# A change to a kernel

A Trainium2 kernel in raw Bass. Each change is traced through the code before it is run; then its result is given, and at the end why.

## The inputs

From the reference program:

~~~python
kernel_name = 'mk_dlrm_tower_d1_rec_r8_b3b4ac'
~~~

The reference program's inputs, by name, type and shape:

~~~text
dense_ctx: float32 [512, 16]
ids: int32 [512, 40]
tbl_0: float32 [1000, 32]
tbl_1: float32 [125000, 32]
tbl_2: float32 [1250, 32]
tbl_3: float32 [1000, 32]
tbl_4: float32 [12500, 32]
tbl_5: float32 [1000, 32]
tbl_6: float32 [125000, 32]
tbl_7: float32 [12500, 32]
tbl_8: float32 [1250, 32]
tbl_9: float32 [125000, 32]
tbl_10: float32 [1250, 32]
tbl_11: float32 [1250, 32]
tbl_12: float32 [1250, 32]
tbl_13: float32 [1000, 32]
tbl_14: float32 [1000, 32]
tbl_15: float32 [12500, 32]
tbl_16: float32 [1250, 32]
tbl_17: float32 [1250, 32]
tbl_18: float32 [1250, 32]
tbl_19: float32 [1250, 32]
tbl_20: float32 [1250, 32]
tbl_21: float32 [12500, 32]
tbl_22: float32 [1250, 32]
tbl_23: float32 [12500, 32]
tbl_24: float32 [1250, 32]
tbl_25: float32 [1000, 32]
tbl_26: float32 [1250, 32]
tbl_27: float32 [1000, 32]
tbl_28: float32 [12500, 32]
tbl_29: float32 [1250, 32]
tbl_30: float32 [125000, 32]
tbl_31: float32 [125000, 32]
tbl_32: float32 [12500, 32]
tbl_33: float32 [1250, 32]
tbl_34: float32 [1250, 32]
tbl_35: float32 [1000, 32]
tbl_36: float32 [1250, 32]
tbl_37: float32 [1000, 32]
tbl_38: float32 [12500, 32]
tbl_39: float32 [1250, 32]
W_top1: float32 [32, 512]
b_top1: float32 [512]
W_top2: float32 [512, 256]
b_top2: float32 [256]
W_top3: float32 [256, 1]
L0_rec_W: float32 [780, 32, 32]
L0_rec_dense_w: float32 [780, 16]
L0_rec_dense_b: float32 [16]
L0_rec_gamma: float32 [16]
L0_rec_beta: float32 [16]
~~~

## The kernel

This version passes the check below.

~~~python
import numpy as np
import concourse.bass as bass
from concourse import mybir
from contextlib import ExitStack
B, F, E, D = 512, 40, 32, 16
CTX = 16
N1, N2 = 512, 256
LN_EPS = 0.001
P = 128
BT = B // P
R = P // E
G = F // R
ROWS_OF = [sum(range(1, j + 1)) for j in range(G)]
NBR = G * (G + 1) // 2
HALVES = 2
BH = B // HALVES
TH = BH // P
CR = 4
NC = -(-NBR // CR)
RAW = 4
PRODS = 3
LAG = 2
RING = 6
XT = 4
HIGH_BITS = 0xFFFFF000
def build(nc, ids, tables, w_nat, w_dense, dense_b, gamma, beta, ctx_in, w1, b1, w2, b2, w3,
          ident_in, sel_in, out):
    fp32, f32r, i32, u32 = mybir.dt.float32, mybir.dt.float32r, mybir.dt.int32, mybir.dt.uint32
    ALU, ACT, AX = mybir.AluOpType, mybir.ActivationFunctionType, mybir.AxisListType
    with ExitStack() as ctx:
        def sb(name, shape, dt=fp32):
            return ctx.enter_context(nc.sbuf_tensor(name, shape, dt))
        def pb(name, shape, dt=fp32):
            return ctx.enter_context(nc.psum_tensor(name, shape, dt))
        def sem(name):
            return ctx.enter_context(nc.semaphore(name))
        w_stack = sb("w_stack", [P, R, NBR, P], f32r)
        x_stack = sb("x_stack", [P, G, R, BH], f32r)
        xT = sb("xT", [P, XT, BH])
        emb = sb("emb", [P, RING, TH, R, E])
        emb_high = sb("emb_high", [P, TH, R, E])
        emb_parts = sb("emb_parts", [P, TH, R, 2, E], f32r)
        wd_sb = sb("wd_sb", [P, NBR * R, D])
        prod = sb("prod", [P, PRODS, R, BH])
        ids_sb = sb("ids_sb", [P, F, BT], i32)
        ident_r = sb("ident_r", [P, P], f32r)
        spread = sb("spread", [P, 4 * R + 2, E], f32r)
        ident_raw = emb_high[:].rearrange("p t r e -> p (t r e)")[:, 0:P]
        ident = ident_r[:].bitcast(fp32)
        early = sb("early", [P, (RAW + 2) * CR * P])
        w_raw = early[:, 0:RAW * CR * P].rearrange("p (u c) -> p u c", u=RAW)
        w_high = early[:, RAW * CR * P:].rearrange("p (u c) -> p u c", u=2)
        w_parts = x_stack[:, G - 2:G].rearrange("p j q b -> p (j q b)").rearrange("p (s u c) -> p s u c", s=2, u=2)
        w_high_r, w_low_r = w_parts[:, 0], w_parts[:, 1]
        w2_sb = early[:, 0:N1 // P * N2].rearrange("p (k n) -> p k n", n=N2)
        a1 = early[:, N1 // P * N2:N1 // P * (N2 + BH)].rearrange("p (k b) -> p k b", b=BH)
        a2 = early[:, N1 // P * (N2 + BH):N1 // P * (N2 + BH) + N2 // P * BH].rearrange("p (k b) -> p k b", b=BH)
        hT = early[:, 5 * CR * P:5 * CR * P + BH]
        catT = early[0:D + CTX, 5 * CR * P + BH:5 * CR * P + 2 * BH]
        y_sb = early[2 * E:2 * E + 1, 5 * CR * P + BH:5 * CR * P + 2 * BH]
        w1_sb = sb("w1_sb", [D + CTX, N1])
        sel = sb("sel", [P, D])
        db_sb = sb("db_sb", [P, 1])
        gcol = sb("gcol", [D + CTX, 1])
        bcol = sb("bcol", [D + CTX, 1])
        b1_sb = sb("b1_sb", [P, N1 // P])
        b2_sb = sb("b2_sb", [P, N2 // P])
        w3_sb = sb("w3_sb", [P, N2 // P])
        h_sb = sb("h_sb", [P, TH, D])
        sq = sb("sq", [P, TH, D])
        var = sb("var", [P, TH])
        std = sb("std", [P, TH])
        rstd = sb("rstd", [P, TH])
        eps = sb("eps", [P, 1])
        cat = sb("cat", [P, BT, D + CTX])
        t_ps = [pb(f"t_ps{i}", [P, R, BH]) for i in range(2)]
        hT_ps = pb("hT_ps", [P, HALVES, BH])
        x_ps = [pb(f"x_ps{i}", [P, 2, BH]) for i in range(2)]
        top_ps = pb("top_ps", [P, BH])
        ids_in = sem("ids_in")
        gathered = [sem(f"gathered{g}") for g in range(HALVES * G)]
        w_in = [sem(f"w_in{i}") for i in range(RAW)]
        w_high_ready = sem("w_high_ready")
        w_split = sem("w_split")
        w_high_kept = sem("w_high_kept")
        w_spread = sem("w_spread")
        w_kept = {e: sem(f"w_kept_{e}") for e in ("act", "dve")}
        ident_kept = sem("ident_kept")
        ident_in_sb = sem("ident_in_sb")
        consts_in = sem("consts_in")
        top_in = sem("top_in")
        memset_done = sem("memset_done")
        high_ready = sem("high_ready")
        x_split = sem("x_split")
        high_kept = sem("high_kept")
        filled = sem("filled")
        kept = sem("kept")
        t_ready = sem("t_ready")
        prod_ready = sem("prod_ready")
        summed = sem("summed")
        h_copied = sem("h_copied")
        centred_ready = sem("centred_ready")
        ln = sem("ln")
        var_ready = sem("var_ready")
        std_ready = sem("std_ready")
        cat_ready = sem("cat_ready")
        cat_turned = sem("cat_turned")
        catT_ready = sem("catT_ready")
        l1_ready = sem("l1_ready")
        a1_ready = sem("a1_ready")
        l2_ready = sem("l2_ready")
        a2_ready = sem("a2_ready")
        y_ready = sem("y_ready")
        y_kept = sem("y_kept")
        stored = sem("stored")
        block = ctx.enter_context(nc.Block())
        NG = HALVES * G
        NS = HALVES * NBR
        FILLS = 2
        ORDER = [(half, J, I) for half in range(HALVES) for J in range(G) for I in range(J + 1)]
        FIRST = [ORDER.index((g // G, g % G, 0)) for g in range(NG)]
        LAST = [ORDER.index((g // G, g % G, g % G)) for g in range(NG)]
        HALF_END = [LAST[G - 1], LAST[NG - 1]]
        AHEAD = 3
        SPLIT_AT, FILL_AT = {}, {}
        for g in range(AHEAD, NG):
            lead = min(5, g % G - 3) if g >= G + 3 else 5
            SPLIT_AT[g] = max(FIRST[g] - lead, FILL_AT[g - 1][1] if g > AHEAD else 0)
            FILL_AT[g] = [min(SPLIT_AT[g] + 1 + k, FIRST[g]) for k in range(FILLS)]
        def split_after_chunk(c):
            return [g for g in range(AHEAD) if c == 4 * (g + 1)]
        def fill_after_chunk(c):
            return [g for g in range(AHEAD) if c == min(4 * (g + 1) + 1, NC - 1)]
        def split_before(s):
            return [g for g in range(AHEAD, NG) if s == SPLIT_AT[g]]
        def fill_before(s, k):
            return [g for g in range(AHEAD, NG) if s == FILL_AT[g][k]]
        KEPT = 5
        def chunk_rows(c):
            return min(CR, NBR - c * CR)
        def copier(c, q):
            return "act" if q < 2 or (q == 2 and c % 2 == 0) else "dve"
        def copied(engine, c, q):
            return sum(copier(*x) == engine for x in ((d, p) for d in range(c + 1) for p in range(R)) if x <= (c, q))
        def w_bank(q):
            return t_ps[q // 2][:, 2 * (q % 2):2 * (q % 2) + 2, :].rearrange("p a b -> p (a b)")
        def keep_spread(c, engine, copy):
            for q in range(R):
                if copier(c, q) == engine:
                    cols = chunk_rows(c) * P
                    copy(w_stack[:, q, c * CR:c * CR + chunk_rows(c), :].rearrange("p k c -> p (k c)"),
                         w_bank(q)[:, 0:cols], R * c + q + 1)
        CONSTS = 16 * R
        TOP = 16 * 10
        def blocks(I, J):
            return R if I < J else R - 1
        LN = 3
        L1, L2 = N1 // P, N2 // P
        PIECES = ([("sums",), ("center",), ("variance",), ("scale",), ("turn",)] + [("layer1", c) for c in range(L1)] +
                  [("layer2", c, k) for c in range(L2) for k in range(L1)] + [("layer3",)])
        TOP_FROM = 1
        def pieces_after(s):
            n = s - HALF_END[0] - LAG - TOP_FROM
            return [PIECES[0]] if s == HALF_END[0] + LAG else [PIECES[n]] if 0 < n < len(PIECES) else []
        def layer_bank(half, layer, c):
            if half < HALVES - 1:
                return top_ps[:]
            return t_ps[c // 2][:, 2 * (c % 2), :] if layer == 1 else x_ps[c][:, 0, :]
        @block.sync
        def _(sp):
            sp.dma_start(ids_sb[:], ids).then_inc(ids_in, 16)
            sp.dma_start(ident_raw, ident_in).then_inc(ident_in_sb, 16)
            for c in range(NC):
                if c >= RAW:
                    sp.wait_ge(w_split, c - RAW + 1)
                sp.dma_start(w_raw[:, c % RAW, 0:chunk_rows(c) * P],
                             w_nat[:, c * CR * P:(c * CR + chunk_rows(c)) * P]).then_inc(w_in[c % RAW], 16)
            for j in range(R):
                sp.dma_start(wd_sb[j * E:(j + 1) * E].rearrange("p k d -> p (k d)"),
                             w_dense[j:j + 1, :].to_broadcast([E, NBR * R * D])).then_inc(consts_in, 16)
            sp.wait_ge(memset_done, 1)
            sp.wait_ge(w_split, NC)
            for dst, src in ((sel[:], sel_in), (db_sb[0:D], dense_b), (gcol[0:D], gamma),
                             (bcol[0:D], beta), (w1_sb[:], w1), (b1_sb[:], b1),
                             (w2_sb, w2.rearrange("(k p) n -> p k n", p=P)), (b2_sb[:], b2),
                             (w3_sb[:], w3),
                             (cat[:, :, D:], ctx_in.rearrange("(t p) c -> p t c", p=P))):
                sp.dma_start(dst, src).then_inc(top_in, 16)
            for half in range(HALVES):
                sp.wait_ge(y_kept, half + 1)
                sp.dma_start(out[:, half * BH:(half + 1) * BH], y_sb).then_inc(stored, 16)
            sp.wait_ge(stored, 16 * HALVES)
        @block.gpsimd
        def _(pool):
            pool.wait_ge(ids_in, 16)
            for g in range(NG):
                half, J = divmod(g, G)
                if g >= RING:
                    pool.wait_ge(x_split, g - RING + 1)
                    pool.wait_ge(filled, FILLS * (g - RING + 1))
                for t in range(TH):
                    for r in range(R):
                        f = J * R + r
                        pool.indirect_dma_start(
                            emb[:, g % RING, t, r, :], None, tables[f],
                            bass.IndirectOffsetOnAxis(ap=ids_sb[:, f, half * TH + t:half * TH + t + 1], axis=0),
                        ).then_inc(gathered[g], 16)
        @block.scalar
        def _(act):
            def keep_high(g):
                act.wait_ge(high_ready, g + 1)
                if g >= 1:
                    act.wait_ge(filled, FILLS * g)
                act.activation(emb_parts[:, :, :, 0, :], emb_high[:], ACT.Copy).then_inc(high_kept, 1)
            def keep_parts(g):
                act.wait_ge(filled, FILLS * g + 1)
                for u in range(2):
                    for place in range(2):
                        act.activation(x_stack[place * 2 * E:(place + 1) * 2 * E, g % G, u::2, :],
                                       x_ps[0][u * 2 * E:(u + 1) * 2 * E], ACT.Copy).then_inc(kept, 1)
            def keep_xT(g):
                act.wait_ge(filled, FILLS * g + 2)
                if g >= XT:
                    act.wait_ge(prod_ready, LAST[g - XT] + 1)
                act.activation(xT[:, g % XT, :], x_ps[1][:, 0, :], ACT.Copy).then_inc(kept, 1)
            def top(half, piece, c=0, k=0):
                if piece == "variance":
                    act.wait_ge(var_ready, half + 1)
                    act.activation(std[:], var[:], ACT.Sqrt, bias=eps[:], scale=1.0 / D).then_inc(std_ready, 1)
                if piece == "turn":
                    act.wait_ge(cat_turned, half + 1)
                    if half == 0:
                        act.wait_ge(top_in, TOP)
                    act.activation(catT, top_ps[0:D + CTX, :], ACT.Identity, bias=bcol[:],
                                   scale=gcol[:]).then_inc(catT_ready, 1)
                if piece == "layer1":
                    act.wait_ge(l1_ready, L1 * half + c + 1)
                    act.activation(a1[:, c, :], layer_bank(half, 1, c), ACT.Relu, bias=b1_sb[:, c:c + 1]).then_inc(a1_ready, 1)
                if piece == "layer2" and k == L1 - 1:
                    act.wait_ge(l2_ready, L2 * half + c + 1)
                    act.activation(a2[:, c, :], layer_bank(half, 2, c), ACT.Relu, bias=b2_sb[:, c:c + 1]).then_inc(a2_ready, 1)
                if piece == "layer3":
                    act.wait_ge(y_ready, half + 1)
                    if half == 1:
                        act.wait_ge(stored, 16)
                    act.activation(y_sb, top_ps[0:1, :], ACT.Copy).then_inc(y_kept, 1)
            act.wait_ge(memset_done, 1)
            act.activation(std[:, 0:1], eps[:], ACT.Sqrt)
            act.wait_ge(ident_in_sb, 16)
            act.activation(ident_r[:], ident_raw, ACT.Copy).then_inc(ident_kept, 1)
            for q in range(R):
                rows = slice(q * E, (q + 1) * E)
                act.activation(spread[rows, 4 * q + 2:4 * q + 4, :], ident_raw[rows, rows].unsqueeze(1).to_broadcast([E, 2, E]),
                               ACT.Copy).then_inc(ident_kept, 1)
            def keep_w_high(c):
                act.wait_ge(w_high_ready, c + 1)
                if c >= 2:
                    act.wait_ge(w_spread, R * (c - 1))
                cols = slice(0, chunk_rows(c) * P)
                act.activation(w_high_r[:, c % 2, cols], w_high[:, c % 2, cols], ACT.Copy).then_inc(w_high_kept, 1)
            def copy_w(dst, src, spread_count):
                act.wait_ge(w_spread, spread_count)
                act.activation(dst, src, ACT.Copy).then_inc(w_kept["act"], 1)
            keep_w_high(0)
            for c in range(NC):
                if c + 1 < NC:
                    keep_w_high(c + 1)
                keep_spread(c, "act", copy_w)
                for g in fill_after_chunk(c):
                    keep_parts(g)
                    keep_xT(g)
                for g in split_after_chunk(c):
                    keep_high(g)
            for s in range(NS):
                for g in split_before(s):
                    keep_high(g)
                for g in fill_before(s, 0):
                    keep_parts(g)
                for g in fill_before(s, 1):
                    keep_xT(g)
                for piece in pieces_after(s):
                    top(0, *piece)
            for piece in PIECES:
                top(1, *piece)
        @block.vector
        def _(dve):
            def split_chunk(c):
                cols = slice(0, chunk_rows(c) * P)
                dve.wait_ge(w_in[c % RAW], 16 * (c // RAW + 1))
                if c >= 2:
                    dve.wait_ge(w_high_kept, c - 1)
                    dve.wait_ge(w_split, c - 1)
                dve.tensor_scalar(w_high[:, c % 2, cols].bitcast(u32), w_raw[:, c % RAW, cols].bitcast(u32),
                                  HIGH_BITS, None, ALU.bitwise_and).then_inc(w_high_ready, 1)
                dve.wait_ge(w_high_ready, c + 1)
                if c >= 2:
                    dve.wait_ge(w_spread, R * (c - 1))
                dve.tensor_tensor(w_low_r[:, c % 2, cols], w_raw[:, c % RAW, cols], w_high[:, c % 2, cols],
                                  ALU.subtract).then_inc(w_split, 1)
            def copy_w(dst, src, spread_count):
                dve.wait_ge(w_spread, spread_count)
                dve.tensor_copy(dst, src).then_inc(w_kept["dve"], 1)
            def split_group(g):
                dve.wait_ge(gathered[g], 16 * R * TH)
                if g >= 1:
                    dve.wait_ge(high_kept, g)
                    dve.wait_ge(x_split, g)
                if g >= 1:
                    dve.wait_ge(filled, FILLS * g)
                x = emb[:, g % RING].rearrange("p t r e -> p (t r) e")
                high = emb_high[:].rearrange("p t r e -> p (t r) e")
                parts = emb_parts[:].rearrange("p t r s e -> p (t r) s e")
                dve.tensor_scalar(high.bitcast(u32), x.bitcast(u32), HIGH_BITS, None,
                                  ALU.bitwise_and).then_inc(high_ready, 1)
                dve.wait_ge(high_ready, g + 1)
                dve.tensor_tensor(parts[:, :, 1, :], x, high, ALU.subtract).then_inc(x_split, 1)
            def top(half, piece, c=0, k=0):
                if piece == "sums":
                    dve.wait_ge(summed, HALF_END[half] + 1)
                    if half == 0:
                        dve.wait_ge(top_in, TOP)
                    dve.tensor_scalar(hT, hT_ps[:, half, :], db_sb[:], None, ALU.add).then_inc(h_copied, 1)
                if piece == "variance":
                    centred = top_ps[:, 0:TH * D].rearrange("p (t d) -> p t d", d=D)
                    dve.wait_ge(centred_ready, half + 1)
                    dve.tensor_copy(h_sb[:], centred).then_inc(ln, 1)
                    dve.wait_ge(ln, LN * half + 1)
                    dve.tensor_tensor(sq[:], h_sb[:], h_sb[:], ALU.mult).then_inc(ln, 1)
                    dve.wait_ge(ln, LN * half + 2)
                    dve.tensor_reduce(var[:], sq[:], AX.X, ALU.add).then_inc(var_ready, 1)
                if piece == "scale":
                    dve.wait_ge(std_ready, half + 1)
                    dve.reciprocal(rstd[:], std[:]).then_inc(ln, 1)
                    dve.wait_ge(ln, LN * half + LN)
                    dve.tensor_tensor(cat[:, half * TH:(half + 1) * TH, 0:D], h_sb[:],
                                      rstd[:].unsqueeze(2).to_broadcast([P, TH, D]), ALU.mult).then_inc(cat_ready, 1)
            dve.memset(spread[:].bitcast(fp32), 0.0)
            dve.memset(hT_ps[:], 0.0)
            dve.memset(db_sb[:], 0.0)
            dve.memset(gcol[:], 1.0)
            dve.memset(bcol[:], 0.0)
            dve.memset(eps[:], LN_EPS).then_inc(memset_done, 1)
            split_chunk(0)
            for c in range(NC):
                if c + 1 < NC:
                    split_chunk(c + 1)
                keep_spread(c, "dve", copy_w)
                for g in split_after_chunk(c):
                    split_group(g)
            for s, (half, J, I) in enumerate(ORDER):
                g = half * G + J
                for ahead in split_before(s):
                    split_group(ahead)
                dve.wait_ge(t_ready, s + 1)
                if I == 0:
                    dve.wait_ge(kept, KEPT * (g + 1))
                if s >= PRODS:
                    dve.wait_ge(summed, s - PRODS + 1)
                n = blocks(I, J)
                dve.tensor_tensor(prod[:, s % PRODS, 0:n, :], t_ps[s % 2][:, 0:n, :],
                                  xT[:, g % XT:g % XT + 1, :].to_broadcast([P, n, BH]), ALU.mult).then_inc(prod_ready, 1)
                for piece in pieces_after(s):
                    top(0, *piece)
            for piece in PIECES:
                top(1, *piece)
        @block.tensor
        def _(pe):
            def fill(g, k):
                if g >= 1:
                    pe.wait_ge(kept, KEPT * g - (1 - k))
                if k == 0:
                    pe.wait_ge(x_split, g + 1)
                    pe.wait_ge(high_kept, g + 1)
                for t in range(TH):
                    cols = slice(t * P, (t + 1) * P)
                    if k == 0:
                        for r in range(0, R, 2):
                            last = pe.matmul(x_ps[0][:, r // 2, cols],
                                             emb_parts[:, t, r:r + 2].rearrange("p r s e -> p (r s e)"),
                                             ident_r[:], start=True, stop=True)
                    else:
                        last = pe.transpose(x_ps[1][:, 0, cols],
                                            emb[:, g % RING, t].rearrange("p r e -> p (r e)"), ident)
                last.then_inc(filled, 1)
            def sum_step(s):
                half, J, I = ORDER[s]
                row = ROWS_OF[J] + I
                pe.wait_ge(prod_ready, s + 1)
                if s == HALF_END[0] + 1:
                    pe.wait_ge(h_copied, 1)
                for q in range(blocks(I, J)):
                    last = pe.matmul(hT_ps[q * E:q * E + D, half, :], wd_sb[:, row * R + q, :], prod[:, s % PRODS, q, :],
                                     start=row == (0 if q < R - 1 else 1), stop=row == (NBR - 1 if q < R - 1 else NBR - 2))
                last.then_inc(summed, 1)
            def top(half, piece, c=0, k=0):
                if piece == "center":
                    pe.wait_ge(h_copied, half + 1)
                    for t in range(TH):
                        last = pe.matmul(top_ps[:, t * D:(t + 1) * D], hT[:, t * P:(t + 1) * P], sel[:], start=True,
                                         stop=True)
                    last.then_inc(centred_ready, 1)
                if piece == "turn":
                    pe.wait_ge(cat_ready, half + 1)
                    for t in range(TH):
                        last = pe.transpose(top_ps[0:D + CTX, t * P:(t + 1) * P], cat[:, half * TH + t, :], ident)
                    last.then_inc(cat_turned, 1)
                if piece == "layer1":
                    if c == 0:
                        pe.wait_ge(catT_ready, half + 1)
                    elif half == 0:
                        pe.wait_ge(a1_ready, c)
                    pe.matmul(layer_bank(half, 1, c), w1_sb[:, c * P:(c + 1) * P], catT, start=True,
                              stop=True).then_inc(l1_ready, 1)
                if piece == "layer2":
                    if c == 0:
                        pe.wait_ge(a1_ready, L1 if half == 0 else L1 * half + k + 1)
                    elif k == 0 and half == 0:
                        pe.wait_ge(a2_ready, c)
                    last = pe.matmul(layer_bank(half, 2, c), w2_sb[:, k, c * P:(c + 1) * P], a1[:, k, :],
                                     start=k == 0, stop=k == L1 - 1)
                    if k == L1 - 1:
                        last.then_inc(l2_ready, 1)
                if piece == "layer3":
                    for k in range(L2):
                        pe.wait_ge(a2_ready, L2 * half + k + 1 if half else L2)
                        last = pe.matmul(top_ps[0:1, :], w3_sb[:, k:k + 1], a2[:, k, :], start=k == 0,
                                         stop=k == L2 - 1)
                    last.then_inc(y_ready, 1)
            pe.wait_ge(ident_kept, 1 + R)
            for c in range(NC):
                cols = slice(0, chunk_rows(c) * P)
                pe.wait_ge(w_high_kept, c + 1)
                pe.wait_ge(w_split, c + 1)
                for q in range(R):
                    if c >= 1:
                        e = copier(c - 1, q)
                        pe.wait_ge(w_kept[e], copied(e, c - 1, q))
                    pe.matmul(w_bank(q)[:, cols], spread[:, 4 * q + 2:4 * q + 6, :].rearrange("p s e -> p (s e)"),
                              w_high_r[:, c % 2, cols], start=True, stop=False)
                    pe.matmul(w_bank(q)[:, cols], spread[:, 4 * q:4 * q + 4, :].rearrange("p s e -> p (s e)"),
                              w_low_r[:, c % 2, cols], start=False, stop=True).then_inc(w_spread, 1)
                for g in fill_after_chunk(c):
                    for k in range(FILLS):
                        fill(g, k)
            for e in w_kept:
                pe.wait_ge(w_kept[e], copied(e, NC - 1, R - 1))
            for s, (half, J, I) in enumerate(ORDER):
                for k in range(FILLS):
                    for g in fill_before(s, k):
                        fill(g, k)
                row = ROWS_OF[J] + I
                if I == 0:
                    pe.wait_ge(kept, KEPT * (half * G + J + 1) - 1)
                if s >= 2:
                    pe.wait_ge(prod_ready, s - 1)
                for q in range(blocks(I, J)):
                    last = pe.matmul(t_ps[s % 2][:, q, :], w_stack[:, q, row, :], x_stack[:, I, q, :],
                                     start=True, stop=True)
                last.then_inc(t_ready, 1)
                if s == LAG:
                    pe.wait_ge(consts_in, CONSTS)
                if s >= LAG:
                    sum_step(s - LAG)
                for piece in pieces_after(s):
                    top(0, *piece)
            for s in range(NS - LAG, NS):
                sum_step(s)
            for piece in PIECES:
                top(1, *piece)
def kernel(**inputs):
    import concourse.bacc as bacc
    from concourse.bass_utils import run_bass_kernel_spmd
    a = {k: np.ascontiguousarray(v) for k, v in inputs.items()}
    arrays = {}
    arrays["ids"] = np.ascontiguousarray(a["ids"].reshape(BT, P, F).transpose(1, 2, 0).astype(np.int32, copy=False))
    for f in range(F):
        arrays[f"tbl_{f}"] = a[f"tbl_{f}"]
    pair = np.full((F, F), -1)
    pair[np.triu_indices(F, 1)] = np.arange(F * (F - 1) // 2)
    w_nat = np.zeros((R, E, NBR, R, E), a["L0_rec_W"].dtype)
    w_dense = np.zeros((R, NBR, R, D), a["L0_rec_dense_w"].dtype)
    for J in range(G):
        for I in range(J + 1):
            for q in range(R):
                for r in range(R):
                    p = pair[I * R + q, J * R + r]
                    if p >= 0:
                        w_nat[q, :, ROWS_OF[J] + I, r, :] = a["L0_rec_W"][p]
                        w_dense[r, ROWS_OF[J] + I, q, :] = a["L0_rec_dense_w"][p]
    arrays["w_nat"] = w_nat.reshape(P, NBR * P)
    arrays["w_dense"] = w_dense.reshape(R, NBR * R * D)
    arrays["dense_b"] = a["L0_rec_dense_b"].reshape(D, 1)
    arrays["gamma"] = a["L0_rec_gamma"].reshape(D, 1)
    arrays["beta"] = a["L0_rec_beta"].reshape(D, 1)
    arrays["ctx_in"] = a["dense_ctx"]
    arrays["w1"] = a["W_top1"]
    arrays["b1"] = np.ascontiguousarray(a["b_top1"].reshape(N1 // P, P).T)
    arrays["w2"] = a["W_top2"]
    arrays["b2"] = np.ascontiguousarray(a["b_top2"].reshape(N2 // P, P).T)
    arrays["w3"] = np.ascontiguousarray(a["W_top3"].reshape(N2 // P, P).T)
    arrays["ident_in"] = np.eye(P, dtype=np.float32)
    arrays["sel_in"] = np.concatenate([np.eye(E, D, dtype=np.float32) -
                                       np.where(np.arange(E)[:, None] < D, np.float32(1 / D), np.float32(0))] * R, axis=0)
    nc = bacc.Bacc("TRN2", target_bir_lowering=False, num_devices=1)
    ap = {n: nc.dram_tensor(n, v.shape, mybir.dt.from_np(v.dtype), kind="ExternalInput").ap() for n, v in arrays.items()}
    out = nc.dram_tensor("out", (B, 1), mybir.dt.float32, kind="ExternalOutput").ap()
    tables = [ap.pop(f"tbl_{f}") for f in range(F)]
    build(nc, tables=tables, out=out.rearrange("b o -> o b"), **ap)
    r = run_bass_kernel_spmd(nc, [arrays], core_ids=[0])
    return r.results[0]["out"]
~~~

## The check

Each version is built for the chip and then run in the instruction-level simulator with its race detector on. The run must end, and the outputs must be finite and agree with the reference within bounds. A version can fail by a data race, a semaphore race, a deadlock, NaN or inf, wrong values, a read of memory that it has not written, or a refusal by the build. The simulator fills memory that was never written with NaN and refuses most reads of bytes that still belong to an earlier tile. The race detector takes semaphore waits and drains, with what follows from them, as order. Queue order serves between TensorE's matmuls and transposes, except in the row-tile case below; on another engine it does not order a compute instruction's write after an earlier compute instruction's read, whatever the distance. It also counts as data races, when nothing orders them, two engines on one PSUM bank and 32-partition quadrant, reads included; two matmuls from different row tiles of one tiling mode into one bank and quadrant; and two Pool instructions in which different Q7 cores both read or both write the same 16 partitions, the cores being counted from each operand's start partition. A wait on an engine's compute instruction covers its earlier compute instructions. Most reads of SBUF or PSUM bytes last written under another tensor's name are refused, padding included.

## Change 1, to the kernel above

~~~diff
--- before.py
+++ after.py
@@ -124,7 +124,7 @@
         AHEAD = 3
         SPLIT_AT, FILL_AT = {}, {}
         for g in range(AHEAD, NG):
-            lead = min(5, g % G - 3) if g >= G + 3 else 5
+            lead = min(5, g % G - 4) if g >= G + 3 else 5
             SPLIT_AT[g] = max(FIRST[g] - lead, FILL_AT[g - 1][1] if g > AHEAD else 0)
             FILL_AT[g] = [min(SPLIT_AT[g] + 1 + k, FIRST[g]) for k in range(FILLS)]
         def split_after_chunk(c):
@@ -158,10 +158,13 @@
         L1, L2 = N1 // P, N2 // P
         PIECES = ([("sums",), ("center",), ("variance",), ("scale",), ("turn",)] + [("layer1", c) for c in range(L1)] +
                   [("layer2", c, k) for c in range(L2) for k in range(L1)] + [("layer3",)])
-        TOP_FROM = 1
+        PER_STEP = 2
+        LAYERS = PIECES.index(("layer1", 0))
         def pieces_after(s):
-            n = s - HALF_END[0] - LAG - TOP_FROM
-            return [PIECES[0]] if s == HALF_END[0] + LAG else [PIECES[n]] if 0 < n < len(PIECES) else []
+            n = s - HALF_END[0] - LAG
+            if n < LAYERS:
+                return [PIECES[n]] if n >= 0 else []
+            return PIECES[LAYERS + (n - LAYERS) * PER_STEP:][:PER_STEP]
         def layer_bank(half, layer, c):
             if half < HALVES - 1:
                 return top_ps[:]
~~~

### Trace

1. The diff, hunk by hunk.
 - Hunk 1: `lead` for g >= 13 becomes `min(5, g % G - 4)`. It moves SPLIT_AT and FILL_AT, hence the program position of `split_group`, `keep_high`, `fill`, `keep_parts`, `keep_xT`. This touches emb_high, emb_parts, x_ps[0..1], x_stack, xT and the semaphores x_split, high_kept, filled, kept.
 - Hunk 2: TOP_FROM goes away, and PER_STEP = 2 and LAYERS = 5 arrive. `pieces_after` issues the half-0 top pieces one step earlier, and two per step from layer1 on. This touches hT, top_ps, a1, a2, y_sb and their semaphores.

2. Constants. G = 10, NG = 20, NBR = 55, NS = 110. FIRST[g] = 55·half + J(J+1)/2, so FIRST[9..15] = 45, 55, 56, 58, 61, 65, 70. HALF_END[0] = 54.

3. Hunk 1, groups before 13 keep lead 5:
 - g=9: split 40, fills 41, 42.
 - g=10: split max(50, 42) = 50, fills 51, 52.
 - g=11: split max(51, 52) = 52, fills 53, 54.
 - g=12: split max(53, 54) = 54, fills 55, 56.

 These equal the old schedule.

4. Hunk 1, from 13 on, by `SPLIT_AT[g] = max(FIRST[g] - lead, ...)`:
 - g=13: 13 % 10 - 4 = -1, so lead = -1. SPLIT_AT = max(61 + 1, 56) = 62.
 - Its fills use `min(SPLIT_AT[g] + 1 + k, FIRST[g])`: min(63, 61) = 61 and min(64, 61) = 61.
 - The old lead was 0, giving split 61 and fills 61, 61.
 - g=14: lead 0, split max(65, 61) = 65, fills 65, 65.
 - g=15: lead 1, split 69, fills 70, 70.
 - g=19: lead 5, split 95, fills 96, 97.

 Only g=13 has its split after its fill. Question: can the fill at step 61 be satisfied by a split programmed at step 62?

5. PE at s=61. The loop runs `for g in fill_before(s, k): fill(g, k)` before the step's matmuls. fill(13, 0) first does `pe.wait_ge(kept, KEPT * g - (1 - k))`, that is 64. Group 12's `keep_parts` and `keep_xT` at steps 55 and 56 bring kept to 65, so it passes. Next come `pe.wait_ge(x_split, g + 1)` = 14 and `pe.wait_ge(high_kept, g + 1)` = 14. Groups 0..12 supply only 13 of each. The fourteenth x_split comes from `split_group(13)` alone.

6. DVE at s=61. `split_before(61)` is empty, since SPLIT_AT[13] = 62. DVE goes on to `dve.wait_ge(t_ready, s + 1)` = 62. The 62nd t_ready is `last.then_inc(t_ready, 1)` in PE's step 61, which stands behind fill(13, 0). Thus PE waits for DVE's step 62, and DVE must pass its step 61 first, waiting on PE's step 61. That is a closed cycle. Each engine executes its own stream, so no later instruction can break it.

7. Could ACT break the cycle? At s=61 `split_before` is empty for ACT too. `keep_parts(13)` waits filled >= 2·13 + 1 = 27, while only 26 are posted. ACT stops there, short of `keep_high(13)` at 62. Pool increments only `gathered`, and its g=19 gather waits x_split >= 14, so it stops as well.

8. Hunk 2 before the stop. Could it fail earlier? n = s - 56: sums at 56, center 57, variance 58, scale 59, turn 60.
 - Step 56: PE issues sum_step(54), giving summed = 55, which meets DVE's `summed, HALF_END[half] + 1`.
 - sum_step(55) at step 57 waits h_copied 1, so the hT_ps bank is not touched by PE while DVE reads it.
 - Center waits h_copied. DVE's copy of `centred` waits centred_ready.
 - ACT's std waits var_ready, DVE's reciprocal waits std_ready, and turn waits cat_ready, which follows the centred read.
 - No fill lies in 57..60, and kept reaches 65 by group 12, so step 58 starts.

 These pieces close on semaphores whatever the step spacing.

9. Hunk 2 beyond the stop, briefly. From 61 the slices are PIECES[5:7], [7:9], ..., and the last is PIECES[17:] at s=67; all 18 pieces are covered once. layer1 c=1 waits `a1_ready, c`, which ACT posts after c=0 of the same step, so a pair in one step has no inversion. PE, DVE and ACT walk the same list. Nothing there is reached anyway.

10. Finding. The earlier top pieces are ordered by their own semaphores, so no race or wrong value was found ahead of step 61. The negative lead for g=13 places its split one step behind its fill, and PE, DVE and ACT then block each other on every schedule. The run is forecast to stop in a deadlock at step 61, with x_split at 13 and t_ready at 61.

Verdict before the run: it deadlocks (chance of passing: 2 in 100).

### Result

The version deadlocked.

~~~text
DeadlockException: Deadlock detected!
simulate(): machine quiescent with 9 timeline(s) still parked — deadlock:
  Core 0: PE waits for DVE, DVE waits for PE.
  Core 0: PE is stuck at I-2555 (EventSemaphore, just before kernel.py:381): x_split (Sem137) is 13 and must be >= 14. DVE I-1429 (TensorTensor, kernel.py:319) would add 1, but comes 5 instructions after I-1421, where DVE is stuck; 6 more instructions would add to it.
  Core 0: DVE is stuck at I-1421 (EventSemaphore, just before kernel.py:363): t_ready (Sem141) is 61 and must be >= 62. PE I-2568 (Matmult, kernel.py:460) would add 1, but comes 11 instructions after I-2555, where PE is stuck; 48 more instructions would add to it.
  Core 0: SP is stuck at I-95 (DMACopy, kernel.py:194): y_kept (Sem157) is 0 and must be >= 1. ACT I-908 (Activation, kernel.py:249) would add 1, but comes 22 instructions after I-874, where ACT is stuck; 1 more instruction would add to it.
  Core 0: ACT is stuck at I-874 (Activation, kernel.py:222): filled (Sem139) is 26 and must be >= 27. PE I-2559 (Matmult, kernel.py:381) would add 1, but comes 4 instructions after I-2555, where PE is stuck; 13 more instructions would add to it.
  Core 0: PL is stuck at I-585 (EventSemaphore, just before kernel.py:207): x_split (Sem137) is 13 and must be >= 14. DVE I-1429 (TensorTensor, kernel.py:319) would add 1, bu
~~~

## Trying a fix

Steps 4 to 6 found this: group 13's lead of -1 puts its split at step 62 behind its fill at step 61. PE therefore holds at x_split 13 of 14, while DVE holds at t_ready 61 of 62. The repair tried here keeps the lead from going below zero.

~~~diff
--- before.py
+++ after.py
@@ -125,5 +125,5 @@
         SPLIT_AT, FILL_AT = {}, {}
         for g in range(AHEAD, NG):
-            lead = min(5, g % G - 4) if g >= G + 3 else 5
+            lead = max(0, min(5, g % G - 4)) if g >= G + 3 else 5
             SPLIT_AT[g] = max(FIRST[g] - lead, FILL_AT[g - 1][1] if g > AHEAD else 0)
             FILL_AT[g] = [min(SPLIT_AT[g] + 1 + k, FIRST[g]) for k in range(FILLS)]
~~~

Group 13 now splits and fills at step 61, where split_before runs ahead of the wait for t_ready, so x_split reaches 14. Group 14 does the same at step 65; later leads stay as changed. The new exposure is the doubled top pieces running past step 61: layer1 chunks wait on a1_ready and layer2 on a2_ready, each posted by an earlier piece in the same list. A hidden bank race is the remaining risk, and it looks small. Chance of passing: 94 in 100.

The patched version passed the check.

The pass confirms that no deadlock or reported race remains with both hunks in; neither hunk ran alone, and the patched version was not run on a chip. The clamp cures the fault, giving up group 13's later split; capping `SPLIT_AT` at `FIRST[g]` would also serve. The forecast's "layer1 chunks wait on a1_ready and layer2 on a2_ready" is false for c = 0: those wait on catT_ready and a1_ready.

## Why change 1 failed

The rule comes from the code's waits and per-engine streams: an increment must not stand, in its own engine's stream, behind a wait that needs the increment's consumer to have passed. Before the change `g % G - 3` was zero at its first use, and DVE's loop puts `split_before(s)` ahead of its t_ready wait. A chip would hang too: the Trainium skill's "Debugging Trainium Hangs" lists an unsatisfiable set of semaphore waits as a cause.

The trace in hindsight. The forecast of a deadlock at step 61 was right, and the deciding steps 4 to 6 hold.

Step 1 is false on one point: it says that the half-0 top pieces come one step earlier, but sums stays at step 56 in both versions, and only the pieces from center on move. The verdict does not rest on it.

The first result settles that nothing stopped the run before step 61. It left open the two-per-step pieces from there on, which step 9 argued from the code. The patched version keeps `PER_STEP = 2` and passed, so that reading now has a simulator run behind it, together with the clamped lead.

To carry over. When a schedule formula gains a smaller offset, evaluate it at the first index where it applies: a negative lead can place a producer a step behind a consumer that is capped separately.
